# A change to a kernel

A Trainium2 kernel in raw Bass. Each change is traced through the code before it is run; then its result is given, and at the end why.

## The inputs

From the reference program:

~~~python
kernel_name = 'mk_seq_preln_d2_jaxref_r8_b31a83'
~~~

The reference program's inputs, by name, type and shape:

~~~text
L0_attn_x: float32 [16, 256, 128]
L0_attn_Wqkv: float32 [128, 384]
L0_attn_bqkv: float32 [384]
L0_attn_Wout: float32 [128, 128]
L0_attn_bout: float32 [128]
L0_ffn_wf: float32 [128, 128]
L0_ffn_uf: float32 [128, 128]
L0_ffn_bf: float32 [128]
L0_ffn_wi: float32 [128, 128]
L0_ffn_ui: float32 [128, 128]
L0_ffn_bi: float32 [128]
L0_ffn_wc: float32 [128, 128]
L0_ffn_uc: float32 [128, 128]
L0_ffn_bc: float32 [128]
L0_ffn_wo: float32 [128, 128]
L0_ffn_uo: float32 [128, 128]
L0_ffn_bo: float32 [128]
L0_ffn_in_c: float32 [128]
L1_attn_w_qkv: float32 [384, 128]
L1_attn_w_out: float32 [128, 128]
L1_ffn_Wr: float32 [128, 16]
L1_ffn_br: float32 [16]
L1_ffn_W1: float32 [16, 128, 256]
L1_ffn_b1: float32 [16, 256]
L1_ffn_W2: float32 [16, 256, 128]
L1_ffn_b2: float32 [16, 128]
~~~

## The kernel

This version passes the check below. Parts that the changes do not touch are left out, as marked.

~~~python
from contextlib import ExitStack
import concourse.bass as bass
from concourse import mybir
F32 = mybir.dt.float32
BF16 = mybir.dt.bfloat16
I32 = mybir.dt.int32
U32 = mybir.dt.uint32
ALU = mybir.AluOpType
ACT = mybir.ActivationFunctionType
AX = mybir.AxisListType
P = 128
B = 16
S = 256
D = 128
H = 16
HD = D // H
TT = S // P
EPS = 1e-5
NG = 4
SIDES = 2
SLOT = 16
WEIGHED_IN = {2: (0,), 3: (1,), 4: (2, 3), 6: (4,), 7: (5,)}
RING = 3
PARTS = 3
HALF = 2
ROWS = 64
MAX_ROW = ROWS - PARTS
PRODUCTS = 6
SCALE = HD ** -0.5
UNITS = 8
AHEAD = 5
DVE_BANK = (0, 1, 1, 1, 1, 0, 1, 1)
ROOT_STEPS = 6
TWO_ONES = 1.0 + 0x3F80 / 2 ** 23
class Signal:
    def __init__(self, nc, ctx, name, per=1):
        self.sem = ctx.enter_context(nc.semaphore(name))
        self.per = per
    def at(self, b, part=None):
        value = b * self.per + (self.per if part is None else part)
        assert not isinstance(value, int) or value > 0
        return value
    def due(self, b, part=None):
        value = b * self.per + (self.per if part is None else part)
        return not isinstance(value, int) or value > 0
def steady(eng, t):
    eng.nop(nofuse=True)
def inverse_root(t, pool, var, root, mark, b):
    y, u, v = root[:, 0, :], root[:, 1, :], root[:, 2, :]
    steady(pool, t)
    pool.tensor_scalar(v, var, EPS, None, ALU.add).then_inc(mark.sem, 1)
    pool.wait_ge(mark.sem, mark.at(b, 1))
    pool.tensor_tensor(y, v, t["power"][:, 0:TT], ALU.pow).then_inc(mark.sem, 1)
    pool.wait_ge(mark.sem, mark.at(b, 2))
    pool.tensor_tensor(u, y, y, ALU.mult).then_inc(mark.sem, 1)
    pool.wait_ge(mark.sem, mark.at(b, 3))
    pool.tensor_tensor(u, u, v, ALU.mult).then_inc(mark.sem, 1)
    pool.wait_ge(mark.sem, mark.at(b, 4))
    steady(pool, t)
    pool.tensor_scalar(u, u, -0.5, 1.5, ALU.mult, ALU.add).then_inc(mark.sem, 1)
    pool.wait_ge(mark.sem, mark.at(b, 5))
    pool.tensor_tensor(y, y, u, ALU.mult).then_inc(mark.sem, 1)
def identity(pool, t):
    pool.memset(t["power"][:, :], -0.5).then_inc(t["const_steps"].sem, 1)
    pool.memset(t["ident"][:, :], 0.0).then_inc(t["const_steps"].sem, 1)
    pool.wait_ge(t["const_steps"].sem, 2)
    pool.affine_select(out=t["ident"][:, :], in_=t["ident"][:, :], compare_op=ALU.not_equal, fill=1.0, base=0, pattern=[[-1, P]],
                       channel_multiplier=1).then_inc(t["consts"].sem, 1)
def constants(pool, t, w):
# ... lines 70 to 95 left out
def attention_and_recurrence(nc, ctx, t, out_dbg=None):
    def sb(name, shape, dt=F32):
        return ctx.enter_context(nc.sbuf_tensor(name, shape, dt))
    def sig(name, per=1):
        return Signal(nc, ctx, name, per)
    with ExitStack() as scope:
        def psum(name, cols=512):
            return scope.enter_context(nc.psum_tensor(name, [P, cols], F32))
        def tmp(name, shape, dt=F32):
            return scope.enter_context(nc.sbuf_tensor(name, shape, dt))
        X, XN2T, state, carry = t["X"], t["XN2T"], t["state"], t["carry"]
        ident, ident16 = t["ident"], t["ident16"]
# ... lines 108 to 114 left out
        stats1, mv1 = [tmp(f"stats1_{r}", [P, TT, 6]) for r in range(RING)], [tmp(f"mv1_{r}", [P, TT, 2]) for r in range(RING)]
        stats2, mv2 = [tmp(f"stats2_{r}", [P, TT, 6]) for r in range(RING)], [tmp(f"mv2_{r}", [P, TT, 2]) for r in range(RING)]
        root1, root2 = [tmp(f"root1_{r}", [P, 3, TT]) for r in range(RING)], [tmp(f"root2_{r}", [P, 3, TT]) for r in range(RING)]
        xn1 = [tmp(f"xn1_{r}", [P, TT, D]) for r in range(RING)]
        xn1T = [tmp(f"xn1T_{r}", [P, S]) for r in range(RING)]
        qk = [tmp(f"qk_{r}", [P, 2, S]) for r in range(RING)]
        part = tmp("part", [P, 2, PARTS, S], BF16)
        rest = tmp("rest", [P, 2, S])
        QS = [tmp(f"QS_{r}", [P, H // HALF, S], BF16) for r in range(RING)]
        KS = [tmp(f"KS_{r}", [P, H // HALF, S], BF16) for r in range(RING)]
        V = [tmp(f"V_{r}", [P, TT, H, 32]) for r in range(RING)]
# ... lines 126 to 130 left out
        OT = [tmp(f"OT_{r}", [P, SIDES, S]) for r in range(RING)]
# ... lines 132 to 139 left out
        p_exp = psum("p_exp", 1024)
# ... lines 141 to 143 left out
        scratch = [nc.dram_tensor(f"scratch_{r}", [2, PRODUCTS, HD, H * S], BF16).ap() for r in range(RING)]
        max_rows = nc.dram_tensor("max_rows", [PARTS, H, S], BF16).ap()
# ... lines 146 to 150 left out
        fill_set = [sig(f"stack_set{r}", 2) for r in range(RING)]
        stats_a, root_a, norm_a = sig("stats_a", 4), sig("root_a", ROOT_STEPS), sig("norm_a", 2)
        xnT_p, xnT_s = sig("xnT_p"), sig("xnT_s")
        qk_p, qk_s = sig("qk_p"), sig("qk_s", 2)
        v_p, v_s = sig("v_p"), sig("v_s")
        split = sig("split", 4)
# ... lines 157 to 174 left out
        LAST = B + 5
        PEEL = 6
        def pipeline(eng, iteration):
            rounds = (B - 2 - PEEL) // RING
            for n in range(-2, PEEL):
                iteration(n, n % RING)
            with eng.Fori(0, rounds, 1) as k:
                for c in range(RING):
                    iteration(k * RING + (PEEL + c), (PEEL + c) % RING)
            for n in range(PEEL + rounds * RING, LAST):
                iteration(n, n % RING)
        def active(n, lag):
            return not isinstance(n, int) or 0 <= n - lag < B
        def at(n, first):
            return isinstance(n, int) and n == first
        def unit_of(n, r, s):
            lag = 1 if s < UNITS - AHEAD else 0
            return n - lag, (r - lag) % RING, (s + AHEAD) % UNITS, active(n, lag)
        block = scope.enter_context(nc.Block())
        @block.sync
        def _(sp):
# ... lines 196 to 201 left out
            def iteration(n, r):
                for step in range(5):
                    for dst, src in t["w2_loads"][2 * step:2 * step + 2] if at(n, step + 1) else []:
                        sp.dma_start(dst[tuple(slice(None) for _ in dst.shape)], src).then_inc(t["w2"]["loaded"].sem, 16)
                def write_parts(b, q, step, pieces):
                    sp.wait_ge(split.sem, split.at(b, step))
                    to = scratch[q].rearrange("j s d (h t) -> j (d h) s t", t=S)
                    for side, i, lo, hi in pieces:
                        source = part[:, 1, i:i + hi - lo, :] if side else part[:, 0, i:i + 1, :].broadcast_to([P, hi - lo, S])
                        sp.dma_start(to[side][:, lo:hi, :], source).then_inc(parts_out.sem, 16)
                if active(n, -1):
                    b, q = n + 1, (r + 1) % RING
                    if stack_in.due(b - 1):
                        sp.wait_ge(stack_in.sem, stack_in.at(b - 1))
                    write_parts(b, q, 1, ((1, 0, 5, 6), (0, 0, 0, 3)))
                if active(n, 1):
                    sp.wait_ge(maxT_s.sem, maxT_s.at(n - 1))
                    sp.dma_start(max_rows.rearrange("i h t -> (i h) t"), maxT[:, :]).then_inc(maxrow_out.sem, 16)
                if active(n, -1):
                    write_parts(n + 1, (r + 1) % RING, 3, ((1, 0, 3, 5), (0, 1, 3, 5)))
                    write_parts(n + 1, (r + 1) % RING, 4, ((1, 0, 0, 3), (0, 2, 5, 6)))
                if active(n, 1):
                    b, q = n - 1, (r - 1) % RING
                    sp.wait_ge(maxrow_out.sem, maxrow_out.at(b))
                    sp.wait_ge(stack_in.sem, stack_in.at(b))
                    for u in range(HALF):
                        row = u * ROWS + MAX_ROW
                        sp.dma_start(QS[q][row:row + PARTS, :, :], max_rows[:, u * H // HALF:(u + 1) * H // HALF, :]).then_inc(maxrow_in.sem, 16)
                if active(n, -1):
                    b, q = n + 1, (r + 1) % RING
                    sp.wait_ge(parts_out.sem, parts_out.at(b))
                    if isinstance(n, int) and b < RING:
                        sp.wait_ge(fill_set[q].sem, fill_set[q].at(0))
                    if score_p.due(b - RING):
                        sp.wait_ge(score_p.sem, score_p.at(b - RING))
                    for side, stack in ((1, KS[q]), (0, QS[q])):
                        rows = scratch[q][side].rearrange("s d c -> (s d) c")
                        for u in range(HALF):
                            sp.dma_start(stack[u * ROWS:u * ROWS + PRODUCTS * HD, :, :], rows[:, u * H // HALF * S:(u + 1) * H // HALF * S])\
                                .then_inc(stack_in.sem, 16)
                if at(n, 1):
                    sp.dma_start(X[:, 20:2 * B, :], xv[:, 20:2 * B, :]).then_inc(x_in[0].sem, 16)
                    sp.dma_start(gates_w[:, :, :], t["gates_w"]).then_inc(w_in.sem, 16)
                    sp.dma_start(gates_u[:, :, :], t["gates_u"]).then_inc(w_in.sem, 16)
                    sp.dma_start(gates_b[:, :], t["gates_b"]).then_inc(w_in.sem, 16)
                    sp.dma_start(c_start[:, :], t["in_c"]).then_inc(w_in.sem, 16)
                steady(sp, t)
            pipeline(sp, iteration)
        @block.gpsimd
        def _(pool):
            identity(pool, t)
            def setup():
                pool.memset(zeros[:, :], 0.0).then_inc(setup_done.sem, 1)
                pool.wait_ge(w_in.sem, w_in.at(0))
                pool.tensor_scalar(gates_uh[:, :, :], gates_u[:, :, :], 0.5, None, ALU.mult).then_inc(setup_done.sem, 1)
                pool.tensor_scalar(gates_bh[:, :], gates_b[:, :], 0.5, None, ALU.mult).then_inc(setup_done.sem, 1)
                pool.wait_ge(setup_done.sem, 3)
                pool.tensor_scalar(state[:, :], zeros[:, :], c_start[:, 0:1], 2.0, ALU.add, ALU.mult)\
                    .then_inc(setup_done.sem, 1)
            def layer_norm(b, mv, root, dst, rt, nm):
                wide = lambda m: m.rearrange("p (i o) -> p i o", o=1).broadcast_to([P, TT, D])
                pool.wait_ge(rt.sem, rt.at(b))
                steady(pool, t)
                pool.tensor_tensor(dst[:, :, :], X[:, bass.ds(2 * b, 2), :], wide(mv[:, :, 0]), ALU.subtract).then_inc(nm.sem, 1)
                pool.wait_ge(nm.sem, nm.at(b, 1))
                pool.tensor_tensor(dst[:, :, :], dst[:, :, :], wide(root[:, 0, :]), ALU.mult).then_inc(nm.sem, 1)
            def split_max(b, q):
                pool.wait_ge(max_s.sem, max_s.at(b))
                if maxT_p.due(b - 1):
                    pool.wait_ge(maxT_p.sem, maxT_p.at(b - 1))
                hs = [maxpart[:, :, i, :] for i in range(PARTS)]
                full = negmax[q][:, :, :, :].rearrange("p i v h -> p i (v h)")
                steady(pool, t)
                pool.tensor_copy(hs[0], full).then_inc(msplit.sem, 1)
                pool.wait_ge(msplit.sem, msplit.at(b, 1))
                pool.tensor_tensor(maxrest[:, :, :], full, hs[0], ALU.subtract).then_inc(msplit.sem, 1)
                pool.wait_ge(msplit.sem, msplit.at(b, 2))
                steady(pool, t)
                pool.tensor_copy(hs[1], maxrest[:, :, :]).then_inc(msplit.sem, 1)
                pool.wait_ge(msplit.sem, msplit.at(b, 3))
                pool.tensor_tensor(hs[2], maxrest[:, :, :], hs[1], ALU.subtract).then_inc(msplit.sem, 1)
            def iteration(n, r):
                if active(n, 1):
                    split_max(n - 1, (r - 1) % RING)
                if active(n, -1):
                    b, q = n + 1, (r + 1) % RING
                    pool.wait_ge(qk_s.sem, qk_s.at(b))
                    if parts_out.due(b - 1):
                        pool.wait_ge(parts_out.sem, parts_out.at(b - 1))
                    steady(pool, t)
                    pool.tensor_copy(part[:, :, 0, :], qk[q][:, :, :]).then_inc(split.sem, 1)
                    pool.wait_ge(split.sem, split.at(b, 1))
                    pool.tensor_tensor(rest[:, :, :], qk[q][:, :, :], part[:, :, 0, :], ALU.subtract).then_inc(split.sem, 1)
                    pool.wait_ge(split.sem, split.at(b, 2))
                    steady(pool, t)
                    pool.tensor_copy(part[:, :, 1, :], rest[:, :, :]).then_inc(split.sem, 1)
                    pool.wait_ge(split.sem, split.at(b, 3))
                    pool.tensor_tensor(part[:, :, 2, :], rest[:, :, :], part[:, :, 1, :], ALU.subtract).then_inc(split.sem, 1)
                if active(n, 4):
                    b = n - 4
                    pool.wait_ge(xn2T_s.sem, xn2T_s.at(b))
                    steady(pool, t)
                    pool.tensor_copy(XN2T[:, b, :], xn2T[:, :]).then_inc(xn2T_k.sem, 1)
                if active(n, -2):
                    b, q = n + 2, (r + 2) % RING
                    pool.wait_ge(stats_a.sem, stats_a.at(b))
                    inverse_root(t, pool, mv1[q][:, :, 1], root1[q], root_a, b)
                    if xnT_p.due(b - RING):
                        pool.wait_ge(xnT_p.sem, xnT_p.at(b - RING))
                    layer_norm(b, mv1[q], root1[q], xn1[q], root_a, norm_a)
                if at(n, -2):
                    pool.wait_ge(qk_w_in.sem, qk_w_in.at(0))
                    pool.tensor_scalar(bqk_s[:, :], bqk[:, :], SCALE, None, ALU.mult).then_inc(bias_set.sem, 1)
                if at(n, 0):
                    constants(pool, t, t["w2"])
                if at(n, 3):
                    setup()
                if active(n, 2):
                    b, q = n - 2, (r - 2) % RING
                    if x1_s.due(b - RING):
                        pool.wait_ge(x1_s.sem, x1_s.at(b - RING))
                    steady(pool, t)
                    pool.tensor_tensor(xb[q][:, :, :], X[:, bass.ds(2 * b, 2), :],
                                       bo[:, :].rearrange("p (o d) -> p o d", o=1).broadcast_to([P, TT, D]), ALU.add)\
                        .then_inc(xb_s.sem, 1)
                if active(n, 3):
                    b, q = n - 3, r
                    pool.wait_ge(stats_b.sem, stats_b.at(b))
                    inverse_root(t, pool, mv2[q][:, :, 1], root2[q], root_b, b)
                    if xn2T_p.due(b - RING):
                        pool.wait_ge(xn2T_p.sem, xn2T_p.at(b - RING))
                    layer_norm(b, mv2[q], root2[q], xn2[q], root_b, norm_b)
            pipeline(pool, iteration)
        @block.vector
        def _(dve):
            def layer_stats(b, stats, mv, st, prev_norm):
                steady(dve, t)
                for i in range(TT):
                    dve.bn_stats(stats[:, i, :], X[:, 2 * b + i, :]).then_inc(st.sem, 1)
                if prev_norm.due(b - RING):
                    dve.wait_ge(prev_norm.sem, prev_norm.at(b - RING))
                for i in range(TT):
                    dve.wait_ge(st.sem, st.at(b, 1 + i))
                    steady(dve, t)
                    dve.bn_aggr(mv[:, i, :], stats[:, i, :]).then_inc(st.sem, 1)
            def row_max(b, q, u, buf):
                i, hp = u // 4, u % 4
                dve.wait_ge(max_p.sem, max_p.at(b, u + 1))
                if u == 0:
                    if msplit.due(b - RING):
                        dve.wait_ge(msplit.sem, msplit.at(b - RING))
                dve.tensor_reduce(negmax[q][:, i, :, 2 * hp:2 * hp + 2], p_dve[buf][:, :].rearrange("p (v w k) -> p v w k", v=HALF, k=S),
                                  AX.X, ALU.max, negate=True).then_inc(max_s.sem, 1)
            def step_cell(b):
                dve.wait_ge(gfi_s.sem, gfi_s.at(b))
                if at(b, 0):
                    dve.wait_ge(setup_done.sem, 4)
                dve.wait_ge(gc_s.sem, gc_s.at(b))
                dve.scalar_tensor_tensor(out=carried[:, :, :], in0=gate[:, :, :], scalar=1.0, in1=carry[:, :, :], op0=ALU.add, op1=ALU.mult)\
                    .then_inc(cell.sem, 1)
                dve.wait_ge(cell.sem, cell.at(b, 1))
                dve.scalar_tensor_tensor(out=state[:, :], in0=carried[:, 0, :], scalar=0.5, in1=carried[:, 1, :], op0=ALU.mult, op1=ALU.add)\
                    .then_inc(cell.sem, 1)
            def quotient(b, i):
                dve.wait_ge(OQ_p.sem, OQ_p.at(b, i + 1))
                if onT_p.due(b - 1):
                    dve.wait_ge(onT_p.sem, onT_p.at(b - 1))
                heads = p_dve[0][:, 0:S].rearrange("p (h c) -> p h c", c=SLOT)
                dve.reciprocal(rz[:, i, :], heads[:, :, HD]).then_inc(rz_s.sem, 1)
                dve.wait_ge(rz_s.sem, rz_s.at(b, i + 1))
                dve.tensor_tensor(on[:, i, :].rearrange("p (h d) -> p h d", d=HD), heads[:, :, 0:HD],
                                  rz[:, i, :].rearrange("p (h o) -> p h o", o=1).broadcast_to([P, H, HD]), ALU.mult)\
                    .then_inc(on_s.sem, 1)
            def iteration(n, r):
                for i in range(4):
                    if at(n, (-2, -1, 0, 2)[i]):
                        dve.wait_ge(x_in[i].sem, 16)
                if at(n, PEEL - 1):
                    dve.wait_ge(x_in[0].sem, 32)
                for s in range(8):
                    b, q, u, on_now = unit_of(n, r, s)
                    if on_now:
                        row_max(b, q, u, DVE_BANK[s])
                    if s == 0 and active(n, 5):
                        step_cell(n - 5)
                    if s in (1, 2) and active(n, 3):
                        quotient(n - 3, s - 1)
                    if s == 3 and active(n, 0):
                        dve.wait_ge(v_p.sem, v_p.at(n))
                        if pv_p.due(n - RING):
                            dve.wait_ge(pv_p.sem, pv_p.at(n - RING))
                        if isinstance(n, int) and n < RING:
                            dve.wait_ge(t["v_set"].sem, 2 * n + 2)
                        if at(n, 0):
                            dve.wait_ge(bv_in.sem, bv_in.at(0))
                        dve.tensor_tensor(V[r][:, :, :, SLOT:SLOT + HD], p_dve[0][:, 0:S].rearrange("p (i h d) -> p i h d", i=TT, d=HD),
                                          bv[:, :].rearrange("p (o h d) -> p o h d", o=1, d=HD).broadcast_to([P, TT, H, HD]), ALU.add)\
                            .then_inc(v_s.sem, 1)
                    if s == 4 and active(n, -2):
                        q = (r + 2) % RING
                        layer_stats(n + 2, stats1[q], mv1[q], stats_a, norm_a)
                    for q in range(RING):
                        if s == 5 and at(n, (-2, -1, -1)[q]):
                            dve.memset(QS[q][:, :, :].bitcast(F32), 0.0).then_inc(fill_set[q].sem, 1)
                            dve.memset(KS[q][:, :, :].bitcast(F32), TWO_ONES).then_inc(fill_set[q].sem, 1)
                            dve.memset(V[q][:, :, :, :], 0.0).then_inc(t["v_set"].sem, 1)
                            dve.wait_ge(t["v_set"].sem, 2 * q + 1)
                            dve.memset(V[q][:, :, :, SLOT + HD:SLOT + HD + 1], 1.0).then_inc(t["v_set"].sem, 1)
                    if s == 6 and active(n, 3):
                        b = n - 3
                        dve.wait_ge(proj_p.sem, proj_p.at(b))
                        dve.wait_ge(xb_s.sem, xb_s.at(b))
                        dve.tensor_tensor(X[:, bass.ds(2 * b, 2), :], p_dve[0][:, 0:S].rearrange("p (i d) -> p i d", i=TT), xb[r][:, :, :], ALU.add)\
                            .then_inc(x1_s.sem, 1)
                    if s == 7 and active(n, 3):
                        b = n - 3
                        dve.wait_ge(x1_s.sem, x1_s.at(b))
                        layer_stats(b, stats2[r], mv2[r], stats_b, norm_b)
            pipeline(dve, iteration)
        @block.scalar
        def _(act):
# ... lines 423 to 429 left out
            def later_loads():
                act.dma_start(bo[:, :], t["bout"].partition_broadcast(P)).then_inc(w_in.sem, 16)
                act.dma_start(Wout[:, :], t["Wout"]).then_inc(w_in.sem, 16)
            def iteration(n, r):
                for s in range(8):
# ... lines 435 to 451 left out
                    if s == 1 and active(n, -1):
                        b, q = n + 1, (r + 1) % RING
                        act.wait_ge(qk_p.sem, qk_p.at(b))
                        if split.due(b - RING):
                            act.wait_ge(split.sem, split.at(b - RING))
                        if at(b, 0):
                            act.wait_ge(bias_set.sem, 1)
                        for j, sc in enumerate((SCALE, 1.0)):
                            act.activation(qk[q][:, j, :], p_misc[:, j * S:(j + 1) * S], ACT.Identity,
                                           bias=(bqk_s if j == 0 else bqk)[:, j:j + 1], scale=sc).then_inc(qk_s.sem, 1)
                        if at(n, 0):
                            later_loads()
# ... lines 464 to 472 left out
                    if s == 3 and active(n, 3):
                        b = n - 3
                        act.wait_ge(onT_p.sem, onT_p.at(b))
                        if proj_p.due(b - 1):
                            act.wait_ge(proj_p.sem, proj_p.at(b - 1))
                        act.activation(onT[:, :], (p_misc if active(n, 2) else p_exp)[:, 0:S], ACT.Copy).then_inc(onT_s.sem, 1)
                    if s == 4 and active(n, 1):
                        b = n - 1
# ... lines 481 to 492 left out
                    if s == 7 and active(n, 4):
                        b = n - 4
                        act.wait_ge(gc_p.sem, gc_p.at(b))
                        act.activation(carry[:, 1, :], (p_misc if active(n, 2) else p_out)[:, 0:S], ACT.Tanh, bias=gates_b[:, 2:3]).then_inc(gc_s.sem, 1)
            def copy_out(b, q, side):
                act.wait_ge(pv_p.sem, pv_p.at(b, 4 * side + 4))
                if side == 0:
                    if OQ_p.due(b - RING):
                        act.wait_ge(OQ_p.sem, OQ_p.at(b - RING))
                act.activation(OT[q][:, side, :], p_out[:, 0:S], ACT.Copy).then_inc(OT_s.sem, 1)
            pipeline(act, iteration)
        @block.tensor
        def _(pe):
            def scores(b, q, s):
                g, kt = s // 2, s % 2
                if prob_s.due(b, s):
                    pe.wait_ge(prob_s.sem, prob_s.at(b, s))
                for w in range(2):
                    for v in range(HALF):
                        rows, h = slice(v * ROWS, (v + 1) * ROWS), 2 * g + w
                        mm = pe.matmul(p_exp[:, (2 * v + w) * S:(2 * v + w + 1) * S], KS[q][rows, h, kt * P:(kt + 1) * P], QS[q][rows, h, :],
                                       start=True, stop=True)
                mm.then_inc(score_p.sem, 1)
# ... lines 516 to 530 left out
            def maxima(b, q, u, buf):
                i, hp = u // 4, u % 4
                for w in range(2):
                    for v in range(HALF):
                        rows, h = slice(v * ROWS, v * ROWS + MAX_ROW), 2 * hp + w
                        mm = pe.matmul(p_dve[buf][:, (2 * v + w) * S:(2 * v + w + 1) * S], QS[q][rows, h, i * P:(i + 1) * P], KS[q][rows, h, :],
                                       start=True, stop=True)
                mm.then_inc(max_p.sem, 1)
            def bank_free(n, s):
                if s == 0:
                    if active(n, 4):
                        pe.wait_ge(x1_s.sem, x1_s.at(n - 4))
                    else:
                        pe.wait_ge(max_s.sem, max_s.at(n - 1, 3))
                elif s == 1:
                    pe.wait_ge(max_s.sem, max_s.at(n - 1, 5))
                elif s == 2:
                    pe.wait_ge(max_s.sem, max_s.at(n - 1, 7))
                elif s == 3:
                    if active(n, 1):
                        pe.wait_ge(max_s.sem, max_s.at(n - 1))
                elif s == 4:
                    pe.wait_ge(max_s.sem, max_s.at(n, 1))
                elif s == 5:
                    pe.wait_ge(v_s.sem, v_s.at(n))
                elif s == 6:
                    pe.wait_ge(max_s.sem, max_s.at(n, 2))
                elif s == 7:
                    pe.wait_ge(max_s.sem, max_s.at(n, 4))
            def turn(dst, src):
                for i in range(TT):
                    mm = pe.transpose(dst[:, i * P:(i + 1) * P], src[:, i, :], ident[:, :])
                return mm
            def for_act(n, r, s):
                b3, b4 = n - 3, n - 4
                if s == 0 and active(n, -1):
                    c, qc = n + 1, (r + 1) % RING
                    pe.wait_ge(norm_a.sem, norm_a.at(c))
                    if active(n, 5):
                        pe.wait_ge(gc_s.sem, gc_s.at(n - 5))
                    elif active(n, 2):
                        pe.wait_ge(maxT_s.sem, maxT_s.at(n - 2))
                    elif active(n, 0):
                        pe.wait_ge(qk_s.sem, qk_s.at(n))
                    turn(p_misc, xn1[qc]).then_inc(xnT_p.sem, 1)
                if s == 1 and active(n, -1):
                    c, qc = n + 1, (r + 1) % RING
# ... lines 578 to 583 left out
                if s == 2 and active(n, 4):
                    pe.wait_ge(norm_b.sem, norm_b.at(b4))
                    if active(n, -1):
                        pe.wait_ge(qk_s.sem, qk_s.at(n + 1))
                    elif not active(n, 3):
                        pe.wait_ge(gfi_s.sem, gfi_s.at(n - 5))
# ... lines 590 to 592 left out
                if s == 3 and active(n, 3):
# ... lines 594 to 598 left out
                    else:
                        pe.wait_ge(qk_s.sem, qk_s.at(n + 1))
                    turn(p_misc if active(n, 2) else p_exp, on).then_inc(onT_p.sem, 1)
                if s == 4 and active(n, 1):
                    pe.wait_ge(msplit.sem, msplit.at(n - 1))
# ... lines 604 to 607 left out
                    else:
                        pe.wait_ge(qk_s.sem, qk_s.at(n + 1))
                    steady(pe, t)
                    for i in range(TT):
# ... lines 612 to 659 left out
                    mm.then_inc(v_p.sem, 1)
                if s == (6 if active(n, 2) else 4) and active(n, 3):
                    pe.wait_ge(onT_s.sem, onT_s.at(b3))
                    if active(n, 0):
                        pe.wait_ge(max_s.sem, max_s.at(n, 3))
                    else:
                        pe.wait_ge(on_s.sem, on_s.at(b3))
                    if at(n, 3):
                        pe.wait_ge(w_in.sem, w_in.at(0))
                    for i in range(TT):
                        mm = pe.matmul(p_dve[0][:, i * P:(i + 1) * P], onT[:, i * P:(i + 1) * P], Wout[:, :], start=True, stop=True)
                    mm.then_inc(proj_p.sem, 1)
            def iteration(n, r):
                if at(n, -1):
                    pe.wait_ge(consts.sem, 1)
                for s in range(8):
                    if active(n, 2):
                        if s == 0:
                            pe.wait_ge(maxrow_in.sem, maxrow_in.at(n - 2))
                        scores(n - 2, (r - 2) % RING, s)
                    b, q, u, on_now = unit_of(n, r, s)
                    if on_now:
                        bank_free(n, s)
                        if u == 0:
                            pe.wait_ge(stack_in.sem, stack_in.at(b))
                            if isinstance(n, int) and n < RING:
                                pe.wait_ge(fill_set[q].sem, fill_set[q].at(0))
                        maxima(b, q, u, DVE_BANK[s])
                    if s == 0 and active(n, 3):
                        weigh(n - 3, r, 6)
                        weigh(n - 3, r, 7)
                    for u in WEIGHED_IN.get(s, ()) if active(n, 2) else ():
                        weigh(n - 2, (r - 2) % RING, u)
                    if s == 2 and not active(n, 2):
                        for_dve(n, r, s)
                        for_act(n, r, s)
                    else:
                        for_act(n, r, s)
                        for_dve(n, r, s)
            pipeline(pe, iteration)
E = 16
HID = 256
TOP = 2
TOKENS = B * S
REGION = TOKENS + P
TILES = 80
ROW = D + 2
NOWHERE = 4 * TOKENS
PAIR = 2
Z2 = 3 * D
PACK = 4
PLAN_STEPS = 19
STRIDE = REGION // P
PLACE_BITS = 10
END_BITS = 13
FIRST_PADS = 4
IDLE_TURNS = 30
FILL = 3
EXPERT = HID + 2 + 2 * D
EXPERT_ROW = EXPERT + D // 2
def linear_attention_and_routing(nc, ctx, t):
    def sig(name, per=1):
        return Signal(nc, ctx, name, per)
    with ExitStack() as scope:
        def psum(name, cols=512):
            return scope.enter_context(nc.psum_tensor(name, [P, cols], F32))
        def tmp(name, shape, dt=F32):
            return scope.enter_context(nc.sbuf_tensor(name, shape, dt))
        X, XN2T, state, ident = t["X"], t["XN2T"], t["state"], t["ident"]
# ... lines 729 to 735 left out
        mv, root = [tmp(f"mv_{r}", [P, 2 * TT, 2]) for r in range(PAIR)], [tmp(f"root_{r}", [P, 4, 2 * TT]) for r in range(PAIR)]
# ... lines 737 to 778 left out
        fill_set, bsplit = sig("fill_set", 2), sig("bsplit", 6)
# ... lines 780 to 783 left out
        def active(n, lag):
            return not isinstance(n, int) or 0 <= n - lag < B
        def at(n, first):
            return isinstance(n, int) and n == first
        def pipeline(eng, iteration, deepest):
            for n in range(B + deepest):
                iteration(n, n % PAIR)
        def plan_tiles(dve):
            n = [0]
            def then(ins):
                n[0] += 1
                ins.then_inc(plan.sem, 1)
                dve.wait_ge(plan.sem, n[0])
# ... lines 797 to 823 left out
            for j, (ahead, n_tiles) in enumerate(((1, TILES + 2), (2, TILES))):
                dve.wait_ge(row_s.sem, 2 + j)
                dve.scalar_tensor_tensor(out=tablef[:, 0, 0:n_tiles], in0=tablef[:, 0, ahead:n_tiles + ahead], scalar=float(E ** ahead),
                                         in1=tablef[:, 0, 0:n_tiles], op0=ALU.mult, op1=ALU.add).then_inc(row_s.sem, 1)
            dve.scalar_tensor_tensor(out=tablef[:, 1, 0:TILES], in0=tablef[:, 1, 1:TILES + 1], scalar=float(1 << PLACE_BITS),
                                     in1=tablef[:, 1, 0:TILES], op0=ALU.mult, op1=ALU.add).then_inc(row_s.sem, 1)
            dve.wait_ge(row_s.sem, 5)
            dve.tensor_copy(tablei[:, :, :], tablef[:, :, 0:TILES]).then_inc(table.sem, 1)
        def fill_pads(eng, q):
            eng.wait_ge(plan.sem, plan.at(0, 4))
            eng.wait_ge(fill_set.sem, fill_set.at(0))
            for pair in range(q, E // 2, 2):
                word = eng.value_load(endi[0:1, 2 * pair:2 * pair + 1], min_val=0, max_val=(TOKENS << END_BITS) + TOKENS)
                for k in range(2):
                    rows = nc.s_assert_within((word >> END_BITS * k) & ((1 << END_BITS) - 1), 0, TOKENS,
                                              skip_runtime_bounds_check_because="no expert has more rows than there are tokens")
                    place = rows + (2 * pair + k) * REGION
                    eng.dma_start(disp[bass.ds(place, P), :], w["fill"][:, :])\
                        .then_inc(pads_first.sem if pair < FIRST_PADS // 2 else pads[q].sem, 16)
        def banks_free(pe):
            pe.wait_ge(x3T_s.sem, x3T_s.at(B - 1))
            pe.wait_ge(qfT_s.sem, qfT_s.at(B - 1))
            pe.wait_ge(onT3_s.sem, onT3_s.at(B - 1))
            pe.wait_ge(x4T_s.sem, x4T_s.at(B - 1))
            pe.wait_ge(t_s.sem, t_s.at(B - 1))
            pe.wait_ge(v3_s.sem, v3_s.at(B - 1))
            pe.wait_ge(kv_s.sem, kv_s.at(B - 1))
            pe.wait_ge(o_s.sem, o_s.at(B - 1))
            pe.wait_ge(x3_s.sem, x3_s.at(B - 1))
            pe.wait_ge(t["row_s"].sem, 5)
            pe.wait_ge(pos_s.sem, pos_s.at(B - 1, 2))
        def sums_free(dve):
            dve.wait_ge(res.sem, res.at(B - 1))
# ... lines 857 to 860 left out
        def _(sp):
# ... lines 862 to 865 left out
            for dst, src in t["w3_loads"]:
                sp.dma_start(dst, src).then_inc(w["loaded3"].sem, 16)
            sp.wait_ge(fill_set.sem, fill_set.at(0))
            sp.dma_start(disp[E * REGION:E * REGION + P, :], w["fill"][:, :]).then_inc(w["loaded3"].sem, 16)
            sp.wait_ge(bsplit.sem, bsplit.at(0))
# ... lines 871 to 875 left out
        def _(pool):
# ... lines 877 to 882 left out
            for i in range(2):
                pool.memset(tiles[i][:, 0:E // 2], 0.0).then_inc(zeros_set.sem, 1)
            pool.memset(w["fill"][:, 0:D + 1], 0.0).then_inc(fill_set.sem, 1)
            pool.memset(w["fill"][:, D + 1:ROW].bitcast(I32), NOWHERE).then_inc(fill_set.sem, 1)
            pool.memset(w["bp"][:, :, :], 0.0).then_inc(bsplit.sem, 1)
            pool.memset(brp[:, :].bitcast(F32), 0.0).then_inc(br_split.sem, 1)
            pool.tensor_copy(br_parts[:, 0, :], w["br"][:, :]).then_inc(br_split.sem, 1)
            pool.wait_ge(br_split.sem, br_split.at(0, 2))
            pool.tensor_tensor(br_rest[:, :], w["br"][:, :], br_parts[:, 0, :], ALU.subtract).then_inc(br_split.sem, 1)
            pool.wait_ge(br_split.sem, br_split.at(0, 3))
            pool.tensor_copy(br_parts[:, 1, :], br_rest[:, :]).then_inc(br_split.sem, 1)
            pool.wait_ge(br_split.sem, br_split.at(0, 4))
            pool.tensor_tensor(br_rest[:, :], br_rest[:, :], br_parts[:, 1, :], ALU.subtract).then_inc(br_split.sem, 1)
            pool.wait_ge(br_split.sem, br_split.at(0, 5))
            pool.tensor_copy(br_parts[:, 2, :], br_rest[:, :]).then_inc(br_split.sem, 1)
            pool.wait_ge(w["biases_in"].sem, w["biases_in"].at(0))
            pool.tensor_copy(bparts[:, 0, :], w["b_all"][:, :]).then_inc(bsplit.sem, 1)
            pool.wait_ge(bsplit.sem, bsplit.at(0, 2))
            pool.tensor_tensor(brest[:, :], w["b_all"][:, :], bparts[:, 0, :], ALU.subtract).then_inc(bsplit.sem, 1)
            pool.wait_ge(bsplit.sem, bsplit.at(0, 3))
            pool.tensor_copy(bparts[:, 1, :], brest[:, :]).then_inc(bsplit.sem, 1)
            pool.wait_ge(bsplit.sem, bsplit.at(0, 4))
            pool.tensor_tensor(brest[:, :], brest[:, :], bparts[:, 1, :], ALU.subtract).then_inc(bsplit.sem, 1)
            pool.wait_ge(bsplit.sem, bsplit.at(0, 5))
            pool.tensor_copy(bparts[:, 2, :], brest[:, :]).then_inc(bsplit.sem, 1)
            def scatter(q, i, k):
                pool.indirect_dma_start(out=disp, out_offset=bass.IndirectOffsetOnAxis(ap=pos[q][:, i, k:k + 1], axis=0),
                                        in_=pay[q][:, k, i, :], in_offset=None).then_inc(sent[q].sem, 16)
            def root_power(m, q):
# ... lines 912 to 921 left out
                steady(pool, t)
                pool.tensor_scalar(root[q][:, 3, :], mv[q][:, :, 1], EPS, None, ALU.add).then_inc(power_s.sem, 1)
                pool.wait_ge(power_s.sem, power_s.at(m, 1))
                pool.tensor_tensor(root[q][:, 0, :], root[q][:, 3, :], t["power"][:, :], ALU.pow).then_inc(power_s.sem, 1)
            def iteration(n, r):
                o = 1 - r
                if active(n, 5):
                    b = n - 5
                    pool.wait_ge(nm4.sem, nm4.at(b))
                    steady(pool, t)
                    pool.tensor_tensor(X[:, bass.ds(2 * b, 2), :], X[:, bass.ds(2 * b, 2), :], pay[o][:, 0, :, 0:D], ALU.add)\
                        .then_inc(res.sem, 1)
                if active(n, 5) and not (isinstance(n, int) and n - 5 < PAIR):
                    b = n - 5
                    pool.wait_ge(sent[b % PAIR].sem, sent[b % PAIR].at(b // PAIR - 1))
                    steady(pool, t)
                    pool.tensor_scalar(pay[o][:, :, :, D + 1].bitcast(I32), pay[o][:, :, :, D + 1].bitcast(I32), float(PAIR * TOP * TT), None, ALU.add)\
                        .then_inc(ids_up.sem, 1)
                if active(n, 5):
                    b = n - 5
                    pool.wait_ge(pos_s.sem, pos_s.at(b))
                    if ids_up.due(b - PAIR, 1):
                        pool.wait_ge(ids_up.sem, ids_up.at(b - PAIR))
                    pool.wait_ge(gate_in.sem, gate_in.at(b))
                    pool.wait_ge(nm4.sem, nm4.at(b))
                    steady(pool, t)
                    scatter(o, 0, 0)
                root_power(n, r)
                if active(n, 5):
                    scatter(o, 0, 1)
                if active(n, 5):
                    scatter(o, 1, 0)
                if active(n, 5):
                    scatter(o, 1, 1)
# ... lines 956 to 958 left out
        def _(dve):
            def root_step(m, q, step):
# ... lines 961 to 963 left out
                if step == 0:
                    dve.wait_ge(power_s.sem, power_s.at(m))
                    dve.tensor_tensor(u, y, y, ALU.mult).then_inc(nw.sem, 1)
                else:
                    dve.wait_ge(nw.sem, nw.at(m, step))
                    if step == 1:
                        dve.scalar_tensor_tensor(out=u, in0=u, scalar=-0.5, in1=v, op0=ALU.mult, op1=ALU.mult).then_inc(nw.sem, 1)
                    elif step == 2:
                        dve.scalar_tensor_tensor(out=y, in0=u, scalar=1.5, in1=y, op0=ALU.add, op1=ALU.mult).then_inc(nw.sem, 1)
                    else:
                        dve.scalar_tensor_tensor(out=shift, in0=mv[q][:, :, 0], scalar=-1.0, in1=y, op0=ALU.mult, op1=ALU.mult).then_inc(nw.sem, 1)
            def wide(ap, shape):
                return ap.broadcast_to(shape)
            def iteration(n, r):
                o = 1 - r
                outs = p_kvo[:, :].rearrange("p (i c) -> p i c", i=TT)
                if at(n, 0):
                    dve.wait_ge(w["loaded"].sem, w["loaded"].at(0))
                    dve.tensor_scalar(uoh[:, :], w["uo"][:, :], 0.5, None, ALU.mult).then_inc(mv_set.sem, 1)
                    for q in range(PAIR):
                        dve.memset(mv[q][:, :, :], 1.0).then_inc(mv_set.sem, 1)
                    dve.wait_ge(mv_set.sem, 1 + PAIR)
                if active(n, 0):
# ... lines 987 to 990 left out
                if active(n, 2):
# ... lines 992 to 995 left out
                    qkp = p_qkv[:, :].rearrange("p (i c) -> p i c", i=TT)[:, :, 0:2 * D]
                    dve.tensor_tensor(t1[:, :, :], qkp, w["cosf"][:, :, :], ALU.mult).then_inc(t_s.sem, 1)
                if active(n, 2):
                    halves = [x.rearrange("p i (g a d) -> p i g a d", a=2, d=HD // 2)
# ... lines 1000 to 1239 left out
            def turn(dst, src):
                for i in range(TT):
                    mm = pe.transpose(dst[:, i * P:(i + 1) * P], src[:, i, 0:P], ident[:, :])
                return mm
# ... lines 1244 to 1362 left out
def experts(nc, ctx, scope, t, banks, before):
    def sig(name, per=1):
        return Signal(nc, ctx, name, per)
    def tmp(name, shape, dt=F32):
        return scope.enter_context(nc.sbuf_tensor(name, shape, dt))
    w, X, ident, disp, back = t["w2"], t["X"], t["ident"], t["disp"], t["back"]
    count = t["count"]
    R3 = 8
    NP = TILES // 2
# ... lines 1372 to 1378 left out
    NB = 4
# ... lines 1380 to 1387 left out
    def pipeline(eng, step, deepest=2):
        for k in range(2):
            for r in range(R3):
                step(k * R3 + r, k, r)
        with eng.Fori(2, NP // R3, 1) as k:
            for r in range(R3):
                step(k * R3 + r, k, r)
        for r in range(deepest):
            step(None, NP // R3, r)
    def behind(i, k, r, lag):
        last = i is None
        i = NP + r if last else i
        if isinstance(i, int) and (i < lag or i - lag >= NP):
            return []
        return [(i - lag, (r - lag) % R3, k if r >= lag else k - 1)]
    def experts_of(eng, held, j, r):
        if r % 2 == 0 or not held:
            held["step"], held["word"] = r, eng.value_load(tablei[0:1, 0, bass.ds(2 * j, 1)], min_val=0, max_val=E ** PACK - 1)
        return [(held["word"] >> 4 * (2 * (r - held["step"]) + h)) & (E - 1) for h in range(2)]
    def expert_pool(pool):
        def step(i, k, r):
            if i is None:
                return
            pool.wait_ge(y_s.sem, y_s.at(i))
            steady(pool, t)
            for h in range(2):
                pool.indirect_dma_start(out=back, out_offset=bass.IndirectOffsetOnAxis(ap=rows[r][:, h, D + 1:ROW].bitcast(U32), axis=0), in_=y[r][:, h, :],
                                        in_offset=None, bounds_check=TOP * TOKENS - 1, oob_is_err=False).then_inc(yout[r].sem, 16)
        pipeline(pool, step)
# ... lines 1417 to 1475 left out
        def turned(i, k, r):
            if i is not None:
                act.wait_ge(x_p.sem, x_p.at(i))
                if hid_p.due(i - R3):
                    act.wait_ge(hid_p.sem, hid_p.at(i - R3))
                act.activation(xT[r][:, :], p_x[r % 2][:, 0:2 * P], ACT.Copy).then_inc(x_s.sem, 1)
        def hidden(i, k, r):
            for j, q, _ in behind(i, k, r, 1):
                act.wait_ge(hid_p.sem, hid_p.at(j))
                act.wait_ge(w_s.sem, w_s.at(j))
                if y_p.due(j - R3):
                    act.wait_ge(y_p.sem, y_p.at(j - R3))
                for h in range(2):
                    for c in range(2):
                        done = act.activation(hid[q][:, h, c, :], p_hid[q % 2][:, (2 * h + c) * P:(2 * h + c + 1) * P], ACT.Gelu,
                                              bias=own[q][:, h, HID + c:HID + c + 1])
                done.then_inc(hid_s.sem, 1)
        def step(i, k, r):
            if isinstance(i, int) and i <= FILL:
                hidden(i, k, r)
                turned(i, k, r)
            else:
                turned(i, k, r)
                hidden(i, k, r)
# ... lines 1500 to 1504 left out
        for _ in range(IDLE_TURNS):
            pe.matmul(p_x[1][:, 0:P], ident[:, :], ident[:, :], start=True, stop=True)
        def turn(i, k, r):
            if i is not None:
                pe.wait_ge(rows_in[r].sem, rows_in[r].at(k))
                if x_s.due(i - 2):
                    pe.wait_ge(x_s.sem, x_s.at(i - 2))
                for h in range(2):
                    mm = pe.transpose(p_x[r % 2][:, h * P:(h + 1) * P], rows[r][:, h, 0:D], ident[:, :])
                mm.then_inc(x_p.sem, 1)
        def hidden(i, k, r):
            for j, q, _ in behind(i, k, r, 1):
                pe.wait_ge(x_s.sem, x_s.at(j))
                pe.wait_ge(w_s.sem, w_s.at(j))
                if hid_s.due(j - 2):
                    pe.wait_ge(hid_s.sem, hid_s.at(j - 2))
                for h in range(2):
                    for c in range(2):
                        mm = pe.matmul(p_hid[q % 2][:, (2 * h + c) * P:(2 * h + c + 1) * P], own[q][:, h, c * P:(c + 1) * P],
                                       xT[q][:, h * P:(h + 1) * P], start=True, stop=True)
                mm.then_inc(hid_p.sem, 1)
        def outputs(i, k, r):
            for j, q, _ in behind(i, k, r, 2):
                if y_s.due(j - 4):
                    pe.wait_ge(y_s.sem, y_s.at(j - 4))
                pe.wait_ge(hid_s.sem, hid_s.at(j))
                for h in range(2):
                    dst = p_y[q % 4][:, h * D:(h + 1) * D]
                    pe.matmul(dst, w["ones16"][:, :], own_b2[q][:, h, :], start=True, stop=False)
                    for c in range(2):
                        first = HID + 2 + c * D
                        mm = pe.matmul(dst, hid[q][:, h, c, :], own[q][:, h, first:first + D], start=False, stop=(c == 1))
                mm.then_inc(y_p.sem, 1)
        def step(i, k, r):
            if isinstance(i, int) and i <= FILL:
                hidden(i, k, r)
                outputs(i, k, r)
                turn(i, k, r)
            else:
                turn(i, k, r)
                hidden(i, k, r)
                outputs(i, k, r)
        pipeline(pe, step)
    return dict(pool=expert_pool, sp=expert_sp, dve=expert_dve, act=expert_act, pe=expert_pe)
def program(nc, x, Wqkv, bqk, bv, Wout, bout, gates_w, gates_u, gates_b, in_c, wo, uo, bo, Wqkv2, Wout2, Wr, br, W1, W2, b2, cosf, sinf, out):
    with ExitStack() as ctx:
        def sb(name, shape, dt=F32):
            return ctx.enter_context(nc.sbuf_tensor(name, shape, dt))
        t = dict(x_dram=x, Wqkv=Wqkv, bqk=bqk, bv=bv, Wout=Wout, bout=bout, gates_w=gates_w, gates_u=gates_u, gates_b=gates_b,
                 in_c=in_c, out=out)
        t["X"], t["XN2T"], t["state"] = sb("X", [P, 2 * B, D]), sb("XN2T", [P, B, S]), sb("carry", [P, 2, S])
        t["carry"] = carry = t["state"]
        t["state"] = carry[:, 0, :]
        t["ident"], t["ident16"] = sb("ident", [P, P]), sb("ident16", [P, P], BF16)
        t["disp"] = nc.dram_tensor("disp", [E * REGION + P, ROW], F32).ap()
        t["back"] = nc.dram_tensor("back", [TOP * TOKENS, D], F32).ap()
# ... lines 1561 to 1564 left out
                           before=sb("before", [P, P], BF16), ones16=sb("ones16", [P, P], BF16), iota_e=sb("iota_e", [P, E]),
# ... lines 1566 to 1582 left out
def kernel(**inputs):
# ... lines 1584 to 1613 left out
    for name, a in laid.items():
        a = np.ascontiguousarray(a)
        arrays[f"in_{name}_dram"] = a
        args.append(nc.dram_tensor(f"in_{name}_dram", a.shape, mybir.dt.from_np(a.dtype), kind="ExternalInput").ap())
    args.append(nc.dram_tensor("out_dram", (TOKENS, D), F32, kind="ExternalOutput").ap())
# ... lines 1619 to 1622 left out
~~~

## The check

Each version is built for the chip and then run in the instruction-level simulator with its race detector on. The run must end, and the outputs must be finite and agree with the reference within bounds. A version can fail by a data race, a semaphore race, a deadlock, NaN or inf, wrong values, a read of memory that it has not written, or a refusal by the build. The simulator fills memory that was never written with NaN and refuses most reads of bytes that still belong to an earlier tile. The race detector takes semaphore waits and drains, with what follows from them, as order. Queue order serves between TensorE's matmuls and transposes, except in the row-tile case below; on another engine it does not order a compute instruction's write after an earlier compute instruction's read, whatever the distance. It also counts as data races, when nothing orders them, two engines on one PSUM bank and 32-partition quadrant, reads included; two matmuls from different row tiles of one tiling mode into one bank and quadrant; and two Pool instructions in which different Q7 cores both read or both write the same 16 partitions, the cores being counted from each operand's start partition. A wait on an engine's compute instruction covers its earlier compute instructions. Most reads of SBUF or PSUM bytes last written under another tensor's name are refused, padding included.

## Change 1, to the kernel above

~~~diff
--- before.py
+++ after.py
@@ -31,6 +31,7 @@
 AHEAD = 5
 DVE_BANK = (0, 1, 1, 1, 1, 0, 1, 1)
 ROOT_STEPS = 6
+IDLE_IN_FILL = {-1: 14}
 TWO_ONES = 1.0 + 0x3F80 / 2 ** 23
 class Signal:
     def __init__(self, nc, ctx, name, per=1):
@@ -45,12 +46,26 @@
         return not isinstance(value, int) or value > 0
 def steady(eng, t):
     eng.nop(nofuse=True)
-def inverse_root(t, pool, var, root, mark, b):
-    y, u, v = root[:, 0, :], root[:, 1, :], root[:, 2, :]
+def root_begun(t, pool, var, root, mark, b):
+    y, v = root[:, 0, :], root[:, 2, :]
     steady(pool, t)
     pool.tensor_scalar(v, var, EPS, None, ALU.add).then_inc(mark.sem, 1)
     pool.wait_ge(mark.sem, mark.at(b, 1))
     pool.tensor_tensor(y, v, t["power"][:, 0:TT], ALU.pow).then_inc(mark.sem, 1)
+def normalized_by_vector(dve, X, mv, root, dst, mark, norm, b):
+    y, u, v = root[:, 0, :], root[:, 1, :], root[:, 2, :]
+    dve.wait_ge(mark.sem, mark.at(b, 2))
+    dve.tensor_tensor(u, y, y, ALU.mult).then_inc(mark.sem, 1)
+    dve.wait_ge(mark.sem, mark.at(b, 3))
+    dve.scalar_tensor_tensor(out=u, in0=u, scalar=-0.5, in1=v, op0=ALU.mult, op1=ALU.mult).then_inc(mark.sem, 1)
+    dve.wait_ge(mark.sem, mark.at(b, 4))
+    dve.scalar_tensor_tensor(out=y, in0=u, scalar=1.5, in1=y, op0=ALU.add, op1=ALU.mult).then_inc(mark.sem, 1)
+    dve.wait_ge(mark.sem, mark.at(b, 5))
+    for i in range(TT):
+        dve.tensor_scalar(dst[:, i, :], X[:, 2 * b + i, :], mv[:, i, 0:1], root[:, 0, i:i + 1], ALU.subtract, ALU.mult).then_inc(norm.sem, 1)
+def inverse_root(t, pool, var, root, mark, b):
+    y, u, v = root[:, 0, :], root[:, 1, :], root[:, 2, :]
+    root_begun(t, pool, var, root, mark, b)
     pool.wait_ge(mark.sem, mark.at(b, 2))
     pool.tensor_tensor(u, y, y, ALU.mult).then_inc(mark.sem, 1)
     pool.wait_ge(mark.sem, mark.at(b, 3))
@@ -283,7 +298,7 @@
             def iteration(n, r):
                 if active(n, 1):
                     split_max(n - 1, (r - 1) % RING)
-                if active(n, -1):
+                if active(n, -1) and not at(n, -1):
                     b, q = n + 1, (r + 1) % RING
                     pool.wait_ge(qk_s.sem, qk_s.at(b))
                     if parts_out.due(b - 1):
@@ -305,10 +320,11 @@
                 if active(n, -2):
                     b, q = n + 2, (r + 2) % RING
                     pool.wait_ge(stats_a.sem, stats_a.at(b))
-                    inverse_root(t, pool, mv1[q][:, :, 1], root1[q], root_a, b)
+                    (root_begun if at(b, 0) else inverse_root)(t, pool, mv1[q][:, :, 1], root1[q], root_a, b)
                     if xnT_p.due(b - RING):
                         pool.wait_ge(xnT_p.sem, xnT_p.at(b - RING))
-                    layer_norm(b, mv1[q], root1[q], xn1[q], root_a, norm_a)
+                    if not at(b, 0):
+                        layer_norm(b, mv1[q], root1[q], xn1[q], root_a, norm_a)
                 if at(n, -2):
                     pool.wait_ge(qk_w_in.sem, qk_w_in.at(0))
                     pool.tensor_scalar(bqk_s[:, :], bqk[:, :], SCALE, None, ALU.mult).then_inc(bias_set.sem, 1)
@@ -352,6 +368,15 @@
                         dve.wait_ge(msplit.sem, msplit.at(b - RING))
                 dve.tensor_reduce(negmax[q][:, i, :, 2 * hp:2 * hp + 2], p_dve[buf][:, :].rearrange("p (v w k) -> p v w k", v=HALF, k=S),
                                   AX.X, ALU.max, negate=True).then_inc(max_s.sem, 1)
+            def first_split():
+                dve.wait_ge(qk_s.sem, qk_s.at(0))
+                dve.tensor_copy(part[:, :, 0, :], qk[0][:, :, :]).then_inc(split.sem, 1)
+                dve.wait_ge(split.sem, split.at(0, 1))
+                dve.tensor_tensor(rest[:, :, :], qk[0][:, :, :], part[:, :, 0, :], ALU.subtract).then_inc(split.sem, 1)
+                dve.wait_ge(split.sem, split.at(0, 2))
+                dve.tensor_copy(part[:, :, 1, :], rest[:, :, :]).then_inc(split.sem, 1)
+                dve.wait_ge(split.sem, split.at(0, 3))
+                dve.tensor_tensor(part[:, :, 2, :], rest[:, :, :], part[:, :, 1, :], ALU.subtract).then_inc(split.sem, 1)
             def step_cell(b):
                 dve.wait_ge(gfi_s.sem, gfi_s.at(b))
                 if at(b, 0):
@@ -400,9 +425,15 @@
                     if s == 4 and active(n, -2):
                         q = (r + 2) % RING
                         layer_stats(n + 2, stats1[q], mv1[q], stats_a, norm_a)
+                        if at(n, -2):
+                            dve.memset(QS[0][:, :, :].bitcast(F32), 0.0).then_inc(fill_set[0].sem, 1)
+                            normalized_by_vector(dve, X, mv1[0], root1[0], xn1[0], root_a, norm_a, 0)
+                        if at(n, -1):
+                            first_split()
                     for q in range(RING):
                         if s == 5 and at(n, (-2, -1, -1)[q]):
-                            dve.memset(QS[q][:, :, :].bitcast(F32), 0.0).then_inc(fill_set[q].sem, 1)
+                            if q:
+                                dve.memset(QS[q][:, :, :].bitcast(F32), 0.0).then_inc(fill_set[q].sem, 1)
                             dve.memset(KS[q][:, :, :].bitcast(F32), TWO_ONES).then_inc(fill_set[q].sem, 1)
                             dve.memset(V[q][:, :, :, :], 0.0).then_inc(t["v_set"].sem, 1)
                             dve.wait_ge(t["v_set"].sem, 2 * q + 1)
@@ -672,6 +703,8 @@
             def iteration(n, r):
                 if at(n, -1):
                     pe.wait_ge(consts.sem, 1)
+                for _ in range(IDLE_IN_FILL.get(n, 0) if isinstance(n, int) else 0):
+                    pe.matmul(p_exp[:, 0:P], ident[:, :], ident[:, :], start=True, stop=True)
                 for s in range(8):
                     if active(n, 2):
                         if s == 0:
@@ -680,6 +713,9 @@
                     b, q, u, on_now = unit_of(n, r, s)
                     if on_now:
                         bank_free(n, s)
+                        if at(b, 0) and u == 0:
+                            for _ in range(IDLE_IN_FILL[-1]):
+                                pe.matmul(p_exp[:, 0:P], ident[:, :], ident[:, :], start=True, stop=True)
                         if u == 0:
                             pe.wait_ge(stack_in.sem, stack_in.at(b))
                             if isinstance(n, int) and n < RING:
~~~

### Trace

1. The hunks, in order.
   - `IDLE_IN_FILL = {-1: 14}` is a new constant.
   - `inverse_root` is cut in two. `root_begun` does the `v` and `y` steps. `normalized_by_vector` does the rest on Vector and writes `xn1[0]`, with `root_a` as `mark` and `norm_a` as `norm`.
   - Pool `iteration` skips the split at n = -1 (`part`, `rest`, `split`).
   - Pool `iteration` calls only `root_begun` for b = 0 and skips `layer_norm` there.
   - Vector gains `first_split()` (`part`, `rest`, `split`, `qk[0]`).
   - Vector at s == 4, n = -2 sets `QS[0]` (`fill_set[0]`) and normalizes block 0. At n = -1 it runs `first_split`.
   - The `QS[q]` memset at s == 5 now runs only for q of 1 or 2.
   - PE issues 14 idle matmuls into `p_exp[:, 0:P]` at n = -1, and 14 more before `maxima` of b = 0, u = 0.

2. Operands of `normalized_by_vector`. `y`, `u`, `v` are [P, TT] fp32 slices of `root1[0]` in SBUF. The final `tensor_scalar` takes `mv[:, i, 0:1]` and `root[:, 0, i:i+1]`, both [P, 1] fp32. The Trainium skill's VectorE page requires two pointer scalars to share a dtype, and they do. The arithmetic is u = -0.5·y²·v, then y = (u + 1.5)·y, the same Newton step as before, followed by (X - mean)·y. The values are right.

3. Data order for block 0. Does Vector read its own fresh results without a wait? The VectorE page warns that a same-engine read after write needs a semaphore. `u` is written with an increment to 3 and read after `mark.at(b, 3)`. It is written again with an increment to 4 and read after `mark.at(b, 4)`. `y` is written with an increment to 5 and read after `mark.at(b, 5)`. `mv1[0]` is covered because Pool waits for `stats_a.at(0)` = 4 and Vector then waits for Pool's mark 2. The two normalization writes go to different `i` slices. No race appears here.

4. Semaphore totals for block 0.
   - `norm_a` has per = 2, and two `tensor_scalar` increments give 2, so `norm_a.at(0)` = 2 is met.
   - `fill_set[0]` has per = 2. The QS memset at s == 4 and the KS memset at s == 5 give 2, so `fill_set[0].at(0)` is met.
   - `root_a` is `sig("root_a", ROOT_STEPS)` with `ROOT_STEPS = 6`. For b = 0, `root_begun` adds two (to 1, then 2). Vector adds three: `tensor_tensor(u, y, y)` to 3, the first `scalar_tensor_tensor` to 4, the second to 5. The normalizing instructions increment `norm.sem`, not `mark.sem`. The total is 5, one short of 6.

5. Does anything supply the sixth increment? The old path had `v`, `y`, `u`, `u`, the `tensor_scalar` with -0.5 and 1.5, and `y`: six. The Vector form fuses the multiply by `v` with the multiply by -0.5 and so has one instruction fewer. The diff changes nothing in the left-out lines, and the printed old code already counted exactly six for block 0 from Pool alone. An unseen extra increment would have let the old Pool waits pass early, and no hunk adds one. `ROOT_STEPS` stays 6.

6. Block 1, by hand. At n = -1 Pool has b = 1 and `at(b, 0)` is false, so it takes `inverse_root`. Before that, `active(n, 1)` is false and the split is skipped by `not at(n, -1)`. Pool waits for `stats_a.at(1)` = 8, which Vector reaches in `layer_stats(1, ...)` at n = -1, s == 4, ahead of `first_split`. In `root_begun` the `tensor_scalar` on `v` raises `root_a` from 5 to 6. The next line is `pool.wait_ge(mark.sem, mark.at(b, 1))`, with value 1·6 + 1 = 7. The only instructions left that increment `root_a` are Pool's own later ones, behind this wait. Vector's helper runs only at n = -2. Pool therefore never passes.

7. What stops after that? Pool never reaches `layer_norm` of block 1, so `norm_a` stays at 2. PE at n = 0, s == 0 waits for `norm_a.at(1)` = 4 and stops as well. Pool's n = 0 split never runs. The stall follows from counts and holds on every schedule.

8. Could a race be reported before the stall? The mark semaphore is shared by Pool and Vector. Pool's 5 to 6 increment follows `stats_a` of block 1, which Vector issues after its `at(0, 5)` wait has passed, so no different increment can meet that wait. Vector's `at(0, 2)` wait can only be met by Pool's two increments.

9. `first_split`. Vector waits for `qk_s.at(0)` = 2. Each step increments `split` and the next one waits 1, 2, 3, for four in all, which matches per = 4. `part` and `rest` have no earlier user. SP's reads wait for `split.at(0, 1)`, `at(0, 3)` and `at(0, 4)`. Pool's first split, for b = 1, would follow `parts_out.at(0)`, and SP issues the last of those DMAs after split 4. This closes both the write order on `rest` and the reuse of `part`. Vector reaches `first_split` without needing Pool's block 1, since the chain to `qk_s` starts from `norm_a.at(0)`. The lines that produce `qk_p` are left out.

10. The `QS[0]` memset at s == 4, n = -2 comes before any DMA into `QS[0]`, because SP waits for `fill_set[0].at(0)` = 2, and the second increment is the KS memset. It sits before the Vector wait on Pool and depends on nothing.

11. Idle matmuls. `ident` is written before `consts` reaches 1, and PE waits for that at n = -1. The target is 128 columns of `p_exp`. `scores` starts at n = 2, and printed readers of `p_exp` such as the `onT` copy need `active(n, 3)`. The second group runs at n = 0, s = 3, where `unit_of` gives u = 0. Both groups come ahead of real use in PE order, and each matmul has `start=True`. Some lines in `weigh`, `for_act` and `iteration` are left out, but none of the printed users conflicts.

12. Loop body. For symbolic n, `at` returns False, so the loop keeps the old Pool paths. Only block 0 is altered, and its missing increment shifts `root_a` for every later block.

13. Weighing. The new accesses are ordered and legal as printed. One fault is certain: `root_a` receives five increments for block 0 where six are counted, and Pool's wait for 7 in block 1 sees 6 with no one left to raise it. The forecast is a hang in the fill of the pipeline, before any output exists.

Verdict before the run: it deadlocks (chance of passing: 2 in 100).

### Result

The version deadlocked.

~~~text
DeadlockException: Deadlock detected!
simulate(): machine quiescent with 12 timeline(s) still parked — deadlock:
  Core 0: PL waits for an instruction of its own.
  The program has branches, so an instruction said to be still to come may never run.
  Core 0: PL is stuck at I-492 (TensorTensor, kernel.py:54): root_a (Sem125) is 6 and must be >= 7. PL I-492 (TensorTensor, kernel.py:54) would add 1, but PL is stuck at it; 70 more instructions would add to it.
  Core 0: SP is stuck at I-76 (DMACopy, kernel.py:226): split (Sem133) is 4 and must be >= 5. PL I-510 (TensorCopy, kernel.py:307) would add 1, but comes 10 instructions after I-492, where PL is stuck; 47 more instructions would add to it.
  Core 0: ACT is stuck at I-2726 (Activation, kernel.py:482): xnT_p (Sem127) is 1 and must be >= 2. PE I-3549 (Matmult, kernel.py:593) would add 1, but comes 2 instructions after I-3547, where 
~~~

## Trying a fix

Steps 4 to 6 found it: Pool's `TensorTensor` I-492 waits for `root_a` at 7 and sees 6, because block 0 gave five increments, not six. A sixth increment is needed; in `normalized_by_vector`, unfusing its Newton step supplies it without changing `ROOT_STEPS` elsewhere.

~~~diff
--- before.py
+++ after.py
@@ -58,8 +58,10 @@
     dve.tensor_tensor(u, y, y, ALU.mult).then_inc(mark.sem, 1)
     dve.wait_ge(mark.sem, mark.at(b, 3))
-    dve.scalar_tensor_tensor(out=u, in0=u, scalar=-0.5, in1=v, op0=ALU.mult, op1=ALU.mult).then_inc(mark.sem, 1)
+    dve.tensor_tensor(u, u, v, ALU.mult).then_inc(mark.sem, 1)
     dve.wait_ge(mark.sem, mark.at(b, 4))
-    dve.scalar_tensor_tensor(out=y, in0=u, scalar=1.5, in1=y, op0=ALU.add, op1=ALU.mult).then_inc(mark.sem, 1)
+    dve.tensor_scalar(u, u, -0.5, 1.5, ALU.mult, ALU.add).then_inc(mark.sem, 1)
     dve.wait_ge(mark.sem, mark.at(b, 5))
+    dve.tensor_tensor(y, y, u, ALU.mult).then_inc(mark.sem, 1)
+    dve.wait_ge(mark.sem, mark.at(b))
     for i in range(TT):
         dve.tensor_scalar(dst[:, i, :], X[:, 2 * b + i, :], mv[:, i, 0:1], root[:, 0, i:i + 1], ALU.subtract, ALU.mult).then_inc(norm.sem, 1)
~~~

Pool brings `root_a` to 2 and Vector's four instructions bring it to 6, so block 1 starts at 7. Vector waits for 6 before it issues the `stats_a` increments that release Pool's block 1, which keeps the shared count ordered. The arithmetic is that of `inverse_root`. The main risk is a fault the stall hid, such as a left-out use of `p_exp` that meets the idle matmuls. The printed orders leave that unlikely. Chance of passing: 88 in 100.

The patched version passed the check.

The pass confirms that a sixth completed increment for block 0 ends the stall, and the check found no second fault behind it; the patched version was not run on a chip. The patch cures the fault. It gives up the fused Newton step, at the price of one more Vector instruction and wait in block 0. `inverse_root` still issues six, so no other place needs mending. The idle matmuls passed only with everything else.

## Why change 1 failed

The deciding rule is the code's own count: `at` multiplies the block number by `per`, so each block must add exactly `ROOT_STEPS`. Before the change `inverse_root` issued all six on Pool for every block, and `layer_norm` waited for the last. The Trainium skill's page on debugging hangs lists unsatisfiable semaphore waits as a cause of hangs, so a chip would hang too.

The trace in hindsight. The forecast was right. Steps 4 and 6 decided it, and they hold.

Step 7's statement that Pool's n = 0 split does not run is confirmed by `split` at 4 with 5 awaited. That value of 4 also shows that `first_split` completed, including the `qk_p` link that step 9 noted as left out. Step 7's stop of PE fits `xnT_p` at 1, though the message is cut before it names PE's wait.

Step 11 rested partly on left-out users of `p_exp`. The patched version keeps those idle matmuls, and the check raised nothing on them.

To carry over. When a change moves, fuses, adds or drops instructions that increment a shared semaphore, even for one block only, recount that block's increments against the semaphore's per-block constant, then evaluate the waits that follow: a shortfall shows at the first one that needs the missing count, here the next block's first wait.
